# A change to a kernel

A Trainium2 kernel in raw Bass. Each change is traced through the code before it is run; then its result is given, and at the end why.

## The inputs

From the reference program:

~~~python
kernel_name = 'mk_audio_tower_d2_tok_audfeat256_r4_0c0dd4'
~~~

The reference program's inputs, by name, type and shape:

~~~text
x: float32 [64, 375, 16]
L0_tok_W: float32 [64, 256]
L0_tok_b: float32 [64]
L0_tok_gamma: float32 [64]
L0_tok_beta: float32 [64]
L0_attn_Wq: float32 [64, 64]
L0_attn_Wk: float32 [32, 64]
L0_attn_Wv: float32 [32, 64]
L0_attn_Wo: float32 [64, 64]
L0_ffn_gate_w: float32 [64, 8]
L0_ffn_gate_b: float32 [8]
L0_ffn_W1: float32 [8, 64, 128]
L0_ffn_b1: float32 [8, 128]
L0_ffn_W2: float32 [8, 128, 64]
L0_ffn_b2: float32 [8, 64]
L1_attn_x_mix: float32 [6, 64]
L1_attn_W_r: float32 [64, 64]
L1_attn_W_k: float32 [64, 64]
L1_attn_W_v: float32 [64, 64]
L1_attn_W_o: float32 [64, 64]
L1_attn_A_w: float32 [64, 64]
L1_attn_B_w: float32 [64, 64]
L1_attn_b_w: float32 [64]
L1_attn_A_a: float32 [64, 64]
L1_attn_B_a: float32 [64, 64]
L1_attn_b_a: float32 [64]
L1_attn_A_g: float32 [64, 128]
L1_attn_B_g: float32 [128, 64]
L1_attn_k_k: float32 [64]
L1_attn_k_a: float32 [64]
L1_attn_r_k: float32 [64]
L1_attn_gn_w: float32 [64]
L1_attn_gn_b: float32 [64]
L1_ffn_route_id: int32 [64]
L1_ffn_Wi: float32 [128, 64]
L1_ffn_bi: float32 [128]
L1_ffn_Wr: float32 [2, 16, 128, 128]
L1_ffn_br: float32 [2, 16, 128]
L1_ffn_Ws: float32 [2, 1, 128, 128]
L1_ffn_bs: float32 [2, 1, 128]
L1_ffn_Wo: float32 [64, 128]
L1_ffn_bo: float32 [64]
~~~

## The kernel

This version passes the check below. Parts that the changes do not touch are left out, as marked.

~~~python
import numpy as np
import concourse.bass as bass
from concourse import mybir
from contextlib import ExitStack
B, S_IN, F_IN = 64, 375, 16
PATCH, STRIDE, D = 16, 8, 64
T = (S_IN - PATCH) // STRIDE + 1
NH, NKV, HD = 8, 4, 8
E, HID = 8, 128
NR = 16
NL = 2
C = 4
PP = B // 2 // C
W = PP * T
LEVELS = (2, 4, 8, 16)
DECAY = -0.6065306597126334
SS_SCALE = 2.0 ** 20
NEG = -1.0e30
GROUPS = [
    [("tokA", 64), ("tokB", 64), ("mean", 128), ("vecs", 36)],
    [("wq", 128), ("wqr", 128), ("wk", 128), ("wkr", 128), ("wv", 2 * NKV * HD), ("cosq", T), ("sinq", T),
     ("cosk", T), ("sink", T), ("headmask", NH), ("identf", 128), ("wo", 128)],
    [("gw", 2 * E), ("gb", E), ("desc", E), ("b1", E), ("w1", E * HID), ("w2", E * D), ("b2", 128)],
    [("Wr", 128), ("Wk", 128), ("Wvf", 128), ("Aw", 128), ("Bw", 128), ("Aa", 128), ("Ba", 128),
     ("Ag", 128), ("Bg", 64), ("Wo", 128), ("reset", W), ("mask4", 4 * T), ("maskL", T), ("negm1", T),
     ("negm1T", T), ("eye2", 2 * T), ("levels", len(LEVELS) * 2 * T), ("row32", 1)],
    [("Wi", 128), ("Ws", NL * 128), ("WoT", 64), ("Rb", NL * 128)],
]
COL, GROUP_OF, N_CONST = {}, {}, 0
GROUP_RANGE = []
for _g, _names in enumerate(GROUPS):
    _start = N_CONST
    for _n, _w in _names:
        COL[_n] = (N_CONST, _w)
        GROUP_OF[_n] = _g
        N_CONST += _w
    GROUP_RANGE.append((_start, N_CONST))
VECS = ["tok_b", "gamma", "beta", "b_w", "b_a", "k_k", "k_a", "r_k", "gn_w", "gn_b", "bi", "bo",
        "eps_ln", "eps_gn", "zero", "ten_ln2", "mix0", "mix1", "mix2", "mix3", "mix4", "mix5", "eidx", "shared",
        "cw_mid", "cw_low", "rb_mid", "rb_low", "feat0", "feat1", "tok0", "tok1", "tok", "early0", "early1"]
H_, N_ = 0, W
def slot(i):
    return i * W
QBD_, KX_, VD_ = 5 * W, 8 * W, 16 * W
PB_ = VD_ + PP * 2 * NKV * 18
PT_ = PB_ + 512
XT_ = PT_ + 512
CH = T + 1
M4_, L_, TT_, U_, Y_ = slot(11), slot(9), slot(3), slot(19), slot(3)
KR_, X_, VT_, LT_, TB_, SA_ = ((slot(1), slot(17)), (slot(5), slot(7)), (slot(1), slot(17)), (slot(10), slot(15)),
                               (slot(5), slot(7)), (slot(5), slot(19)))
WG1_ = slot(19) + PP * D
ARENA = WG1_ + 2 * PP * 128
CW_ = slot(13) + 160
SEMS = """rb_steps r_steps g_steps cst0 cst1 cst2 cst3 cst4 cst_bf ids psum0 init oneka rb_split
r_id r_oh wsI wsum
tok_mm tok_y h0 ln_mean ln_xc ln_sq ln_var ln_log ln_rs ln_out
q_mm q_mul q_sum q_bd k_mm k_mul k_sum kx v_mm vd s_mm s_max s_sub s_exp pt_mm pt_ev pv_mm o_rec att
attT_mm attT wo_mm h1
gate_mm g_sub g_exp cw cwT_mm c_hi c_r c_mid cwT b2_mm b2_add
hid_mm gelu y_mm cwb y_mul acc
delta xi xa xi_late rk_mm rk vw_mm vw aw_mm aw_aa aw_sg ab_mm ab g_hid g_sig gg_mm gg cs ep em kk0 kk_sq kk_mm kk_cl kk_ln kk_rs
kk bt0 bt tk kp kt kr1 krr krb bon0 bon_mm bon vt_mm vt vd_hi
m_mm m_ev lv1 tt1 ltb ttb lt32 sab x_mm x_ev t_mm t_ev u_mm u_ev y_mm2 y_ev z_mm z_ev w_mm sa o_mm o_ev
gn_a bonb gn_g ro_mm h3 f_mm f_relu r_mm r_relu fo_mm fo out_done""".split()
LNS = ["lt", "l1", "l2", "l3", "gn", "l4"]
SEMS += [f"x{c}" for c in range(C)] + [f"wg{l}_{c}" for l in range(NL) for c in range(C)]
LAG = 2
def schedule():
    order = []
    def stage(*steps):
        for name, i in steps:
            order.extend((name, i, c) for c in range(C))
    def norm(k):
        stage(("mean", k), ("var", k))
    stage(("tok", 0))
    norm(0)
    norm(1)
    stage(("q", 0), ("k", 0), ("v", 0), ("s", 0), ("e", 0))
    units = [(i, c) for i in range(PP) for c in range(C)]
    for n in range(len(units) + LAG):
        if n < len(units):
            i, c = units[n]
            order.append(("t", i, c))
            if i < PP - 1:
                order.append(("s", i + 1, c))
        if n >= LAG:
            i, c = units[n - LAG]
            order.append(("pv", i, c))
        if 1 <= n <= len(units):
            i, c = units[n - 1]
            if i < PP - 1:
                order.append(("e", i + 1, c))
    stage(("attT", 0), ("wo", 0))
    norm(2)
    stage(("gate", 0))
    order.append(("top2", 0, 0))
    stage(("hid", 0), ("cwT", 0), ("cw2", 0), ("b2", 0), ("y", 0))
    for i in range(1, E):
        stage(("hid", i), ("y", i))
    norm(3)
    for c in range(C + 1):
        if c < C:
            order += [("mixes", 0, c), ("rk", 0, c)]
        if c:
            order.append(("vw", 0, c - 1))
    stage(("aw", 0), ("ab", 0), ("gh", 0), ("gg", 0), ("kk", 0), ("bon", 0), ("kb", 0), ("m", 0), ("m", 1),
          ("vt", 0))
    for i in range(len(LEVELS)):
        stage(("lx", i), ("lt", i))
    stage(("u", 0), ("y2", 0), ("z", 0), ("w", 0), ("o", 0))
    norm(4)
    stage(("ro", 0))
    norm(5)
    stage(("f", 0), ("r", 0), ("r", 1), ("fo", 0))
    return order
ORDER = schedule()
COUNT = {}
for _name, _i, _c in ORDER:
    COUNT[_name, _i, _c] = 1 + sum(1 for key in COUNT if key[0] == _name)
def audio_tower(nc, xT, consts, masks_bf, route, wr, out):
    fp32, bf16, i32 = mybir.dt.float32, mybir.dt.bfloat16, mybir.dt.int32
    ALU, ACT, AX = mybir.AluOpType, mybir.ActivationFunctionType, mybir.AxisListType
    ctx = ExitStack()
    with ctx:
        def sb(name, shape, dt):
            return ctx.enter_context(nc.sbuf_tensor(name, shape, dt))
        sem = {n: ctx.enter_context(nc.semaphore(n)) for n in SEMS}
        K = sb("K", [128, N_CONST], fp32)
        KB = sb("KB", [128, 128 + T + E * 128], bf16)
        arena = sb("arena", [128, C, ARENA], fp32)
        WG0 = sb("WG0", [128, B, 128], fp32)
        rid = sb("rid", [1, B], i32)
        ride = sb("ride", [1, B], i32)
        ridb = sb("ridb", [3 * (NR + 1), B], i32)
        oneh = sb("oneh", [3 * (NR + 1), B], bf16)
        rb_split = sb("rb_split", [3 * (NR + 1), 2, NL * 128], bf16)
        smax = sb("smax", [128, C, NH], fp32)
        orec = sb("orec", [128, C, NH], fp32)
        oneka = sb("oneka", [128, 1], fp32)
        PS = ctx.enter_context(nc.psum_tensor("PS", [128, 2 * C, 512], fp32))
        def k(name, lo=0, hi=None, p0=0, p1=128):
            o, w = COL[name]
            return K[p0:p1, o + lo:o + (w if hi is None else hi)]
        def vec(name):
            o = COL["vecs"][0] + VECS.index(name)
            return K[:, o:o + 1]
        def a(c, off, n=W, p0=0, p1=128):
            return arena[p0:p1, c, off:off + n]
        def pair(ap, t=T):
            return ap.rearrange("q (p t) -> q p t", t=t)
        def bank(c, b, n=W, lo=0, p0=0, p1=128):
            return PS[p0:p1, 2 * c + b, lo:lo + n]
        def both(c, n=W):
            return PS[:, 2 * c:2 * c + 2, 0:n]
        def over_pairs(ap, n=PP):
            return ap.unsqueeze(1).broadcast_to([ap.shape[0], n, ap.shape[1]])
        def half(c, off, j, lo, n, rows=T):
            return arena[64 * j:64 * j + rows, c, off + lo:off + lo + n]
        def halves(ap):
            return ap.rearrange("q (b w) -> q b w", b=2)
        def to_bank(c, b, n, j, i, rows):
            return PS[64 * j:64 * j + rows, 2 * c + b, n * i:n * i + n]
        def m2(c):
            return a(c, M4_, 4 * W).rearrange("q (p u t) -> q p u t", u=4, t=T)[:, :, 2, :]
        def values_of(c, hh):
            vd = a(c, VD_, PP * 2 * NKV * 18, 64 * hh, 64 * hh + 64)
            to = vd.rearrange("q (p j g u) -> q p j g u", j=2, g=NKV, u=18)[:, :, :, :, 9 * hh:9 * hh + HD]
            ones = vd.rearrange("q (r u) -> q r u", u=18)[:, :, 9 * hh + HD]
            return to, ones, [bank(c, j, PP * NKV * HD, 0, 64 * hh, 64 * hh + 64).rearrange(
                "q (p g d) -> q p g d", g=NKV, d=HD) for j in range(2)]
        def gate(r, n=C * PP * E):
            return a(0, slot(14) + C * PP * E * r, n)
        def part_bf(c, i):
            return a(c, slot(i), W // 2).bitcast(bf16)
        rtmp = a(0, ARENA - 4 * B, 4 * B, 0, 1).rearrange("q (r b) -> q r b", b=B)
        identb, maskb, selb = KB[:, 0:128], KB[:, 128:128 + T], KB[:, 128 + T:]
        LN_EXP = "natural_log_exp_and_others"
        NORM_SLOTS = {p: (slot(2), slot(3)) for p in LNS}
# ... lines 180 to 182 left out
        def _(sp):
            def load_consts(g):
                lo, hi = GROUP_RANGE[g]
                sp.dma_start(K[:, lo:hi], consts[:, lo:hi]).then_inc(sem[f"cst{g}"], 16)
# ... lines 187 to 196 left out
            for l in range(NL):
                for c in range(C):
                    if l == 1:
                        sp.wait_ge(sem["h1"], c + 1)
                    for j in range(2):
                        for i in range(PP):
                            b = 32 * j + PP * c + i
                            e = sp.value_load(ride[0:1, b:b + 1], min_val=0, max_val=NR)
                            n = PP * j + i
                            dst = WG0[:, 2 * PP * c + n, :] if l == 0 else a(c, WG1_ + 128 * n, 128)
                            sp.dma_start(dst, wr[:, bass.ds(e * 128 + l * (NR + 1) * 128, 128)]).then_inc(
                                sem[f"wg{l}_{c}"], 16)
# ... lines 209 to 213 left out
        def _(pool):
# ... lines 215 to 219 left out
            def shared_plus_identity():
                pool.wait_ge(sem["cst4"], 16)
                pool.wait_ge(sem["cst1"], 16)
                for l in range(NL):
                    ws = k("Ws", 128 * l, 128 * l + 128)
                    g.tensor_tensor(ws, ws, k("identf"), ALU.add).then_inc(sem["wsI"], 1)
            def add_shared(l, c):
                pool.wait_ge(sem["wsI"], l + 1)
                pool.wait_ge(sem[f"wg{l}_{c}"], 16 * 2 * PP)
                w = WG0[:, 2 * PP * c:2 * PP * (c + 1), :] if l == 0 else a(c, WG1_, 2 * PP * 128).rearrange(
                    "q (b n) -> q b n", n=128)
                shared = k("Ws", 128 * l, 128 * l + 128).unsqueeze(1).broadcast_to([128, 2 * PP, 128])
                g.tensor_tensor(w, w, shared, ALU.add).then_inc(sem["wsum"], 1)
            for name, i, c in ORDER:
# ... lines 234 to 249 left out
                elif name == "y":
                    pool.wait_ge(sem["y_mul"], n)
                    if i:
                        pool.wait_ge(sem["acc"], COUNT["y", i - 1, c])
                    g.tensor_tensor(a(c, H_), a(c, H_), a(c, slot(3 + i % 2)), ALU.add).then_inc(sem["acc"], 1)
                elif name == "mixes":
                    pool.wait_ge(sem["xa"], n)
# ... lines 257 to 283 left out
        def _(act):
            s = nc.scalar
            loaded = [None]
            def tables(name):
                if loaded[0] != name:
                    s.preload_act_table_set(name)
                    loaded[0] = name
            tables(LN_EXP)
            act.wait_ge(sem["cst0"], 16)
            for name, i, c in ORDER:
# ... lines 294 to 299 left out
                    act.wait_ge(sem["ln_xc"], n)
                    s.activation(a(c, sq), a(c, xc), ACT.Square).then_inc(sem["ln_sq"], 1)
                elif name == "var":
                    sq = NORM_SLOTS[LNS[i]][1]
                    tables(LN_EXP)
                    act.wait_ge(sem["ln_var"], n)
                    s.activation(a(c, sq), bank(c, 1), ACT.Ln,
                                 bias=vec("eps_gn" if LNS[i] == "gn" else "eps_ln")).then_inc(sem["ln_log"], 1)
                    act.wait_ge(sem["ln_log"], n)
                    s.activation(a(c, sq), a(c, sq), ACT.Exp, scale=-0.5).then_inc(sem["ln_rs"], 1)
                elif name == "q":
                    if c == 0:
                        act.wait_ge(sem["init"], C)
                    act.wait_ge(sem["q_sum"], n)
                    for j in range(2):
                        r0, r1 = 64 * j, 64 * j + 64
                        qb = a(c, QBD_, PP * 128, r0, r1).rearrange("q (p t) -> q p t", t=128)
                        last = s.copy(qb[:, :, 64 * j:64 * j + T], pair(a(c, slot(2), W, r0, r1)))
                    last.then_inc(sem["q_bd"], 1)
                elif name == "v":
                    act.wait_ge(sem["v_mm"], n)
                    to, ones, source = values_of(c, 1)
                    s.copy(ones, vec("tok")[64:128, :].broadcast_to([64, PP * 2 * NKV]))
                    for j in range(2):
                        last = s.activation(to[:, :, j], source[j], ACT.Copy, scale=vec("tok")[64:128, :])
                    last.then_inc(sem["vd_hi"], 1)
                elif name == "e":
                    pb = a(c, PB_, 512).rearrange("q (h t) -> q h t", t=64)[:, :, 0:T]
                    tables(LN_EXP)
                    act.wait_ge(sem["s_sub"], COUNT["s", i, c])
                    s.activation(pb, pb, ACT.Exp).then_inc(sem["s_exp"], 1)
                elif name == "t":
                    act.wait_ge(sem["pt_mm"], n)
                    s.copy(a(c, PT_, 512).rearrange("q (r t) -> q r t", t=64)[:, :, 0:T],
                           bank(c, 1, 512).rearrange("q (r t) -> q r t", t=64)[:, :, 0:T]).then_inc(sem["pt_ev"], 1)
                elif name == "attT":
                    act.wait_ge(sem["attT_mm"], n)
                    s.copy(a(c, slot(4)), bank(c, 0)).then_inc(sem["attT"], 1)
                elif name == "top2":
                    tables(LN_EXP)
                    act.wait_ge(sem["g_sub"], n)
                    s.activation(gate(0), gate(0), ACT.Exp).then_inc(sem["g_exp"], 1)
                elif name == "cwT":
                    act.wait_ge(sem["cwT_mm"], n)
                    s.copy(part_bf(c, 10), bank(c, 1)).then_inc(sem["c_hi"], 1)
                elif name == "cw2":
                    act.wait_ge(sem["c_r"], n)
                    s.copy(part_bf(c, 11), a(c, slot(5))).then_inc(sem["c_mid"], 1)
                elif name == "hid":
                    tables("gelu_and_others")
                    act.wait_ge(sem["hid_mm"], n)
                    s.activation(halves(a(c, slot(6), 2 * W)), both(c), ACT.Gelu,
                                 bias=k("b1", i, i + 1)).then_inc(sem["gelu"], 1)
                elif name == "y":
                    act.wait_ge(sem["y_mm"], n)
                    s.copy(a(c, slot(8)), bank(c, 1)).then_inc(sem["cwb"], 1)
                elif name == "mixes":
                    act.wait_ge(sem["delta"], n)
                    for u in (4, 5):
                        last = s.activation(a(c, slot(3 + u)), a(c, slot(2)), ACT.Copy, scale=vec(f"mix{u}"))
                    last.then_inc(sem["xa"], 1)
                elif name == "rk":
                    act.wait_ge(sem["rk_mm"], n)
                    s.copy(halves(a(c, slot(9), 2 * W)), both(c)).then_inc(sem["rk"], 1)
                elif name == "vw":
                    tables("sigmoid_and_others")
                    act.wait_ge(sem["vw_mm"], n)
                    s.copy(a(c, slot(11)), bank(c, 0))
                    s.activation(a(c, slot(12)), bank(c, 1), ACT.Tanh).then_inc(sem["vw"], 1)
                    act.wait_ge(sem["kk0"], n)
                    s.activation(a(c, slot(4)), a(c, slot(3)), ACT.Square).then_inc(sem["kk_sq"], 1)
                elif name == "aw":
                    tables("sigmoid_and_others")
                    act.wait_ge(sem["aw_mm"], n)
                    s.activation(a(c, slot(14)), bank(c, 1), ACT.Sigmoid, bias=vec("b_w")).then_inc(sem["aw_sg"], 1)
                elif name == "ab":
                    tables("sigmoid_and_others")
                    act.wait_ge(sem["ab_mm"], n)
                    s.activation(a(c, slot(15)), bank(c, 0), ACT.Sigmoid, bias=vec("b_a")).then_inc(sem["ab"], 1)
                elif name == "gh":
                    tables("sigmoid_and_others")
                    act.wait_ge(sem["g_hid"], n)
                    s.activation(halves(a(c, slot(16), 2 * W)), both(c), ACT.Sigmoid).then_inc(sem["g_sig"], 1)
                elif name == "gg":
                    act.wait_ge(sem["gg_mm"], n)
                    s.copy(a(c, slot(16)), bank(c, 0)).then_inc(sem["gg"], 1)
                elif name == "kk":
                    tables(LN_EXP)
                    act.wait_ge(sem["cs"], n)
                    s.activation(a(c, slot(13)), a(c, slot(12)), ACT.Exp, scale=DECAY).then_inc(sem["ep"], 1)
                    act.wait_ge(sem["kp"], n)
                    s.activation(a(c, slot(14)), a(c, slot(12)), ACT.Exp, scale=-DECAY).then_inc(sem["em"], 1)
                    act.wait_ge(sem["kk_cl"], n)
                    s.activation(a(c, slot(4)), a(c, slot(4)), ACT.Ln, scale=SS_SCALE).then_inc(sem["kk_ln"], 1)
                    act.wait_ge(sem["kk_ln"], n)
                    s.activation(a(c, slot(4)), a(c, slot(4)), ACT.Exp, scale=-0.5,
                                 bias=vec("ten_ln2")).then_inc(sem["kk_rs"], 1)
                elif name == "kb":
                    act.wait_ge(sem["krr"], n)
                    for j in range(2):
                        kr = a(c, KR_[j], 2 * W).rearrange("q (p u t) -> q p u t", u=2, t=T)
                        last = s.activation(kr[:, :, 1, :], pair(a(c, slot(12))), ACT.Copy, scale=vec(f"feat{j}"))
                    last.then_inc(sem["krb"], 1)
                elif name == "m":
                    act.wait_ge(sem["m_ev"], n)
                    p0, p1 = i * PP // 2, (i + 1) * PP // 2
                    for j in range(2):
                        last = s.activation(pair(a(c, LT_[j]))[:, p0:p1], m2(c)[:, p0:p1], ACT.Copy, scale=vec(f"tok{j}"))
                    last.then_inc(sem["ltb"], 1)
# ... lines 409 to 424 left out
                elif name == "u":
                    act.wait_ge(sem["u_mm"], n)
                    s.copy(a(c, U_, 512), bank(c, 0, 512)).then_inc(sem["u_ev"], 1)
                elif name == "y2":
                    act.wait_ge(sem["ttb"], n)
                    act.wait_ge(sem["y_mm2"], n)
                    s.copy(a(c, Y_, 512), bank(c, 1, 512)).then_inc(sem["y_ev"], 1)
                elif name == "z":
                    act.wait_ge(sem["z_mm"], n)
# ... lines 434 to 437 left out
                elif name == "o":
                    act.wait_ge(sem["o_mm"], n)
                    s.copy(a(c, slot(9)), bank(c, 0)).then_inc(sem["o_ev"], 1)
                elif name == "f":
                    act.wait_ge(sem["f_mm"], n)
                    s.activation(halves(a(c, slot(2), 2 * W)), both(c), ACT.Relu, bias=vec("bi")).then_inc(sem["f_relu"], 1)
                elif name == "r":
                    act.wait_ge(sem["r_mm"], n)
                    s.activation(halves(a(c, slot(4 if i == 0 else 2), 2 * W)), both(c), ACT.Relu).then_inc(
                        sem["r_relu"], 1)
        @block.vector
        def _(dve):
# ... lines 450 to 485 left out
            for name, i, c in ORDER:
                n = COUNT[name, i, c]
                if name == "mean":
                    src = slot(9) if LNS[i] == "gn" else H_
                    dve.wait_ge(sem["ln_mean"], n)
                    v.tensor_tensor(a(c, NORM_SLOTS[LNS[i]][0]), a(c, src), bank(c, 0),
                                    ALU.subtract).then_inc(sem["ln_xc"], 1)
                elif name == "var":
                    xc, sq = NORM_SLOTS[LNS[i]]
                    dst = xc if LNS[i] in ("lt", "gn") else N_
                    dve.wait_ge(sem["ln_rs"], n)
                    v.tensor_tensor(a(c, dst), a(c, xc), a(c, sq), ALU.mult).then_inc(sem["ln_out"], 1)
# ... lines 498 to 516 left out
                elif name in ("q", "k"):
                    if c == 0:
                        dve.wait_ge(sem["cst1"], 16)
                    d0, d1 = (slot(2), slot(3)) if name == "q" else (slot(4), PT_)
                    dve.wait_ge(sem[f"{name}_mm"], n)
                    v.tensor_tensor(pair(a(c, d0)), pair(bank(c, 0)), over_pairs(k(f"cos{name}")), ALU.mult)
# ... lines 523 to 555 left out
                elif name == "top2":
                    dve.wait_ge(sem["cst2"], 16)
                    dve.wait_ge(sem["gate_mm"], C)
                    steps = [0]
                    def step(instruction):
                        steps[0] += 1
                        instruction.then_inc(sem["g_steps"], 1)
                        dve.wait_ge(sem["g_steps"], steps[0])
                    def rows(r):
                        return gate(r).rearrange("q (r e) -> q r e", e=E)
                    def chunks(ap):
                        return ap.rearrange("q (c p e) -> q c p e", c=C, e=E)
                    def wide(ap):
                        return ap.unsqueeze(2).broadcast_to([128, C * PP, E])
                    prob, equal, first, rest = rows(0), rows(1), rows(2), rows(3)
                    top = gate(4, C * PP)
                    desc = k("desc").unsqueeze(1).broadcast_to([128, C * PP, E])
                    logits = PS.rearrange("q (c b) n -> q c b n", b=2)[:, :, 0, 0:small].rearrange(
                        "q c (p e) -> q c p e", e=E)
                    step(v.tensor_tensor(chunks(gate(0)), logits,
                                         k("gb").unsqueeze(1).unsqueeze(1).broadcast_to([128, C, PP, E]), ALU.add))
                    step(v.tensor_reduce(top, prob, AX.X, ALU.max))
                    v.tensor_tensor(prob, prob, wide(top), ALU.subtract).then_inc(sem["g_sub"], 1)
                    dve.wait_ge(sem["g_exp"], 1)
                    step(v.tensor_reduce(top, prob, AX.X, ALU.add))
                    step(v.reciprocal(top, top))
                    step(v.tensor_tensor(prob, prob, wide(top), ALU.mult))
                    for source, taken in ((prob, first), (rest, equal)):
                        step(v.tensor_reduce(top, source, AX.X, ALU.max))
                        step(v.tensor_tensor(equal, source, wide(top), ALU.is_equal))
                        step(v.tensor_tensor(equal, equal, desc, ALU.mult))
                        step(v.tensor_reduce(top, equal, AX.X, ALU.max))
                        step(v.tensor_tensor(taken, equal, wide(top), ALU.is_equal))
                        if taken is first:
                            step(v.scalar_tensor_tensor(out=rest, in0=first, scalar=-2.0, in1=prob, op0=ALU.mult,
                                                        op1=ALU.add))
                    step(v.tensor_tensor(equal, equal, first, ALU.add))
                    for cc in range(C):
                        def thrice(r):
                            return gate(r)[:, cc * small:(cc + 1) * small].rearrange(
                                "q (p e) -> q p e", e=E).unsqueeze(2).broadcast_to([128, PP, 3, E])
                        v.tensor_tensor(a(cc, CW_, 3 * small).rearrange("q (p r e) -> q p r e", r=3, e=E), thrice(1),
                                        thrice(0), ALU.mult).then_inc(sem["cw"], 1)
                elif name == "cwT":
                    dve.wait_ge(sem["c_hi"], n)
                    v.scalar_tensor_tensor(out=a(c, slot(5)), in0=part_bf(c, 10), scalar=vec("cw_mid"), in1=bank(c, 1),
                                           op0=ALU.mult, op1=ALU.add).then_inc(sem["c_r"], 1)
                elif name == "cw2":
                    dve.wait_ge(sem["c_mid"], n)
                    v.scalar_tensor_tensor(out=part_bf(c, 12), in0=part_bf(c, 11), scalar=vec("cw_low"),
                                           in1=a(c, slot(5)), op0=ALU.mult, op1=ALU.add).then_inc(sem["cwT"], 1)
                elif name == "b2":
                    dve.wait_ge(sem["b2_mm"], n)
                    v.tensor_tensor(a(c, H_), a(c, H_), bank(c, 0), ALU.add).then_inc(sem["b2_add"], 1)
                elif name == "y":
                    dve.wait_ge(sem["cwb"], n)
                    if i >= 2:
                        dve.wait_ge(sem["acc"], COUNT["y", i - 2, c])
                    v.tensor_tensor(a(c, slot(3 + i % 2)), bank(c, 0), a(c, slot(8)), ALU.mult).then_inc(sem["y_mul"], 1)
                elif name == "rk":
                    if c == 0:
                        dve.wait_ge(sem["cst3"], 16)
                        dve.wait_ge(sem["oneka"], 1)
                    dve.wait_ge(sem["rk"], n)
                    v.tensor_scalar(a(c, slot(3)), a(c, slot(10)), vec("k_k"), None, ALU.mult).then_inc(sem["kk0"], 1)
                elif name == "aw":
                    dve.wait_ge(sem["aw_mm"], n)
                    v.tensor_copy(a(c, slot(13)), bank(c, 0)).then_inc(sem["aw_aa"], 1)
                    dve.wait_ge(sem["aw_sg"], n)
                    v.tensor_tensor_scan(a(c, slot(12)), k("reset"), a(c, slot(14)), 0.0, ALU.mult,
                                         ALU.add).then_inc(sem["cs"], 1)
                elif name == "gh":
                    dve.wait_ge(sem["ab"], n)
                    dve.wait_ge(sem["cs"], n)
                    v.tensor_scalar(a(c, slot(14)), a(c, slot(15)), vec("k_a"), oneka[:], ALU.mult,
                                    ALU.add).then_inc(sem["tk"], 1)
                    dve.wait_ge(sem["tk"], n)
                    v.tensor_tensor(a(c, slot(10)), a(c, slot(10)), a(c, slot(14)), ALU.mult).then_inc(sem["kp"], 1)
                elif name == "gg":
                    dve.wait_ge(sem["g_hid"], n)
                    dve.wait_ge(sem["kp"], n)
                    v.scalar_tensor_tensor(out=a(c, slot(8)), in0=a(c, slot(9)), scalar=vec("r_k"), in1=a(c, slot(10)),
                                           op0=ALU.mult, op1=ALU.mult).then_inc(sem["bon0"], 1)
                elif name == "kk":
                    dve.wait_ge(sem["kk_mm"], n)
                    v.tensor_scalar(a(c, slot(4)), bank(c, 1), float(D), 1e-24, ALU.mult,
                                    ALU.max).then_inc(sem["kk_cl"], 1)
                elif name == "kb":
                    dve.wait_ge(sem["em"], n)
                    v.tensor_tensor(a(c, slot(7)), a(c, slot(10)), a(c, slot(14)), ALU.mult).then_inc(sem["kt"], 1)
                    dve.wait_ge(sem["kk_rs"], n)
                    v.tensor_tensor(a(c, slot(3)), a(c, slot(3)), a(c, slot(4)), ALU.mult).then_inc(sem["kk"], 1)
                    dve.wait_ge(sem["kk"], n)
                    for j in range(2):
                        kr = a(c, KR_[j], 2 * W).rearrange("q (p u t) -> q p u t", u=2, t=T)
                        v.scalar_tensor_tensor(out=kr[:, :, 0, 1:T], in0=pair(a(c, slot(3)))[:, :, 1:T],
                                               scalar=vec(f"feat{j}"), in1=pair(a(c, slot(13)))[:, :, 0:T - 1],
                                               op0=ALU.mult, op1=ALU.mult)
                        last = v.tensor_scalar(kr[:, :, 0, 0:1], pair(a(c, slot(3)))[:, :, 0:1], vec(f"feat{j}"), None,
                                               ALU.mult)
                    last.then_inc(sem["kr1"], 1)
                elif name == "bon":
                    dve.wait_ge(sem["bon_mm"], n)
                    v.scalar_tensor_tensor(out=a(c, slot(8)), in0=bank(c, 1), scalar=float(D), in1=a(c, slot(11)),
                                           op0=ALU.mult, op1=ALU.mult).then_inc(sem["bon"], 1)
                elif name == "m":
                    dve.wait_ge(sem["m_mm"], n)
                    src = PS[:, 2 * c:2 * c + 2, 0:10 * T].rearrange("q b (i u) -> q b i u", u=5 * T)
                    m4 = a(c, M4_ + i * 2 * W, 2 * W).rearrange("q (b i u) -> q b i u", b=2, u=4 * T)
                    lm = a(c, L_ + i * (W // 2), W // 2).rearrange("q (b i u) -> q b i u", b=2, u=T)
                    v.tensor_tensor(m4, src[:, :, :, 0:4 * T],
                                    k("mask4").unsqueeze(1).unsqueeze(1).broadcast_to([128, 2, 2, 4 * T]),
# ... lines 668 to 678 left out
                elif name == "lt":
                    dve.wait_ge(sem["t_mm"], n)
                    if i < len(LEVELS) - 1:
                        tt = halves(a(c, TT_, 2 * W))
                        v.tensor_tensor(tt, tt, both(c), ALU.subtract).then_inc(sem["t_ev"], 1)
                    else:
                        tt = a(c, TT_, 2 * W).rearrange("q (p u t) -> q p u t", u=2, t=T)[:, :, 1, :]
                        v.tensor_tensor(tt, tt, pair(bank(c, 1)), ALU.subtract).then_inc(sem["t_ev"], 1)
# ... lines 687 to 699 left out
        def _(pe):
            def mm(o, l, r, start=True, stop=True):
                return nc.tensor.matmul(o, l, r, start=start, stop=stop)
            def m4(c, p, u):
                return a(c, M4_ + (4 * p + u) * T, T)
            def tt(c, p, u):
                return a(c, TT_ + (2 * p + u) * T, T)
# ... lines 707 to 709 left out
            for name, i, c in ORDER:
# ... lines 711 to 718 left out
                elif name == "mean":
                    ready = {"lt": ("tok_y", c + 1), "l1": ("h0", c + 1), "l2": ("h1", c + 1),
                             "l3": ("acc", COUNT["y", E - 1, c]), "gn": ("o_ev", c + 1), "l4": ("h3", c + 1)}[LNS[i]]
                    pe.wait_ge(sem[ready[0]], ready[1])
                    src = slot(9) if LNS[i] == "gn" else H_
                    mm(bank(c, 0), k("mean"), a(c, src)).then_inc(sem["ln_mean"], 1)
                elif name == "var":
# ... lines 726 to 744 left out
                elif name == "s":
                    pe.wait_ge(sem["kx"], n)
                    if i == 0:
                        if c == 0:
                            pe.wait_ge(sem["cst_bf"], 16)
                        pe.wait_ge(sem["vd_hi"], c + 1)
                        pe.wait_ge(sem["q_bd"], c + 1)
                        pe.wait_ge(sem["vd"], c + 1)
                    else:
                        pe.wait_ge(sem["s_sub"], COUNT["s", i - 1, c])
                    mm(bank(c, 0).rearrange("q (h t) -> q h t", t=T), identb,
                       maskb.unsqueeze(1).broadcast_to([128, NH, T]), stop=False)
                    mm(bank(c, 0), a(c, QBD_ + 128 * i, 128), a(c, KX_ + i * W), start=False).then_inc(sem["s_mm"], 1)
                elif name == "t":
                    pe.wait_ge(sem["s_exp"], COUNT["e", i, c])
                    if i:
                        pe.wait_ge(sem["att"], COUNT["pv", i - 1, c])
                    for g in range(NKV):
                        last = nc.tensor.transpose(bank(c, 1, 128, 128 * g), a(c, PB_ + 128 * g, 128), k("identf"))
                    last.then_inc(sem["pt_mm"], 1)
                elif name == "pv":
                    pe.wait_ge(sem["pt_ev"], COUNT["t", i, c])
                    for g in range(NKV):
                        for j in range(2):
                            last = mm(bank(c, 1, 18, 128 * g + T, 64 * j, 64 * j + T),
                                      a(c, PT_ + 128 * g + 64 * j, T, 0, 64 + T),
                                      a(c, VD_ + ((i * 2 + j) * NKV + g) * 18, 18, 0, 64 + T))
                    last.then_inc(sem["pv_mm"], 1)
                elif name == "attT":
                    pe.wait_ge(sem["att"], COUNT["pv", PP - 1, c])
                    for p, j in pairs:
                        last = mm(bank(c, 0, T, p * T, 64 * j, 64 * j + 64), a(c, slot(2) + p * D, D),
                                  k("identf", 64 * j, 64 * j + T))
                    last.then_inc(sem["attT_mm"], 1)
                elif name == "wo":
                    pe.wait_ge(sem["attT"], n)
                    mm(bank(c, 1), k("wo"), a(c, slot(4))).then_inc(sem["wo_mm"], 1)
                elif name == "gate":
                    if c == 0:
                        pe.wait_ge(sem["cst2"], 16)
                    pe.wait_ge(sem["ln_out"], COUNT["var", 2, c])
                    for p, j in pairs:
                        last = mm(to_bank(c, 0, E, j, p, T), a(c, N_ + p * T, T), k("gw", j * E, j * E + E))
                    last.then_inc(sem["gate_mm"], 1)
                elif name == "cwT":
                    pe.wait_ge(sem["cw"], n)
                    pe.wait_ge(sem["gelu"], COUNT["hid", 0, c])
                    for p, j in pairs:
                        last = mm(to_bank(c, 1, T, j, p, 3 * E), a(c, CW_ + 3 * p * E, 3 * E), k("identf", 64 * j, 64 * j + T))
                    last.then_inc(sem["cwT_mm"], 1)
                elif name == "b2":
                    pe.wait_ge(sem["c_r"], n)
                    mm(bank(c, 0), k("b2"), a(c, slot(5))).then_inc(sem["b2_mm"], 1)
                elif name == "hid":
                    if i == 0:
                        pe.wait_ge(sem["g_steps"], 1)
                    else:
                        pe.wait_ge(sem["y_mul"], COUNT["y", i - 1, c])
                    for j in range(2):
                        last = mm(bank(c, j), k("w1", i * HID, i * HID + HID, 64 * j, 64 * j + 64), half(c, N_, j, 0, W, 64))
                    last.then_inc(sem["hid_mm"], 1)
                elif name == "y":
                    if i == 0:
                        pe.wait_ge(sem["cwT"], n)
                        pe.wait_ge(sem["b2_add"], n)
                    pe.wait_ge(sem["gelu"], n)
                    for j in range(2):
                        mm(bank(c, 0, W, 0, 64 * j, 64 * j + 64), k("w2", i * D, i * D + D), a(c, slot(6 + j)))
                    mm(bank(c, 1), selb[:, i * 128:i * 128 + 128], part_bf(c, 12)).then_inc(sem["y_mm"], 1)
                elif name == "rk":
                    if c == 0:
                        pe.wait_ge(sem["cst3"], 16)
                    pe.wait_ge(sem["xi"], 4 * n)
                    mm(bank(c, 0), k("Wr"), a(c, slot(3)))
                    mm(bank(c, 1), k("Wk"), a(c, slot(5))).then_inc(sem["rk_mm"], 1)
                elif name == "vw":
                    pe.wait_ge(sem["rk"], n)
                    mm(bank(c, 0), k("Wvf"), a(c, slot(6)))
                    mm(bank(c, 1), k("Aw"), a(c, slot(4))).then_inc(sem["vw_mm"], 1)
                elif name == "aw":
                    pe.wait_ge(sem["xi_late"], n)
                    pe.wait_ge(sem["vw"], n)
                    mm(bank(c, 0), k("Aa"), a(c, slot(7)))
                    mm(bank(c, 1), k("Bw"), a(c, slot(12))).then_inc(sem["aw_mm"], 1)
                elif name == "ab":
                    pe.wait_ge(sem["aw_aa"], n)
                    mm(bank(c, 0), k("Ba"), a(c, slot(13))).then_inc(sem["ab_mm"], 1)
                elif name == "gh":
                    pe.wait_ge(sem["ab"], n)
                    pe.wait_ge(sem["aw_sg"], n)
                    for j in range(2):
                        last = mm(bank(c, j), k("Ag", 0, 128, 64 * j, 64 * j + 64), half(c, slot(8), j, 0, W, 64))
                    last.then_inc(sem["g_hid"], 1)
                elif name == "gg":
                    pe.wait_ge(sem["g_sig"], n)
                    for j in range(2):
                        last = mm(bank(c, 0, W, 0, 64 * j, 64 * j + 64), k("Bg"), a(c, slot(16 + j)))
                    last.then_inc(sem["gg_mm"], 1)
                elif name == "kk":
                    pe.wait_ge(sem["kk_sq"], n)
                    mm(bank(c, 1), k("mean"), a(c, slot(4))).then_inc(sem["kk_mm"], 1)
                elif name == "bon":
                    pe.wait_ge(sem["bon0"], n)
                    pe.wait_ge(sem["kk_cl"], n)
                    mm(bank(c, 1), k("mean"), a(c, slot(8))).then_inc(sem["bon_mm"], 1)
                elif name == "m":
                    if i == 0:
                        for ready in ("bt", "kt", "krb", "kr1", "bon"):
                            pe.wait_ge(sem[ready], COUNT["kk", 0, c])
                    else:
                        pe.wait_ge(sem["m_ev"], COUNT["m", 0, c])
                    for q in range(PP // 2):
                        p = i * PP // 2 + q
                        kt, bt = a(c, slot(7) + p * T, T), a(c, slot(5) + p * T, T)
                        for u in range(3):
                            for j in range(2):
                                kr = KR_[j] + 2 * p * T
                                l, r = [(kt, a(c, kr, 2 * T)), (bt, a(c, kr, 2 * T)), (a(c, kr, T), bt)][u]
                                col = (q % 2) * 5 * T + 2 * T * u
                                last = mm(PS[64 * j:64 * j + T, 2 * c + q // 2, col:col + (1 if u == 2 else 2) * T], l, r)
                    last.then_inc(sem["m_mm"], 1)
                elif name == "vt":
# ... lines 867 to 870 left out
                elif name == "lx":
                    if i == 0:
                        pe.wait_ge(sem["tt1"], COUNT["m", 1, c])
                        pe.wait_ge(sem["ltb"], COUNT["m", 1, c])
                        pe.wait_ge(sem["vt"], COUNT["vt", 0, c])
                    else:
                        pe.wait_ge(sem["t_ev"], COUNT["lt", i - 1, c])
                    for p, j in pairs:
                        last = mm(to_bank(c, 0, T, j, p, T), a(c, LT_[j] + p * T, T), tt(c, p, 0))
                    last.then_inc(sem["x_mm"], 1)
                elif name == "lt":
                    pe.wait_ge(sem["x_ev"], n)
                    for p in range(PP):
                        if i < len(LEVELS) - 1:
# ... lines 885 to 888 left out
                            for j in range(2):
                                last = mm(PS[64 * j:64 * j + T, 2 * c + p // 4, lo + T:lo + 2 * T],
                                          a(c, X_[j] + p * T, T), tt(c, p, 1))
                        else:
                            for j in range(2):
                                last = mm(to_bank(c, 1, T, j, p, T), a(c, X_[j] + p * T, T), tt(c, p, 1))
# ... lines 895 to 939 left out
                elif name == "r":
                    if i == 0:
                        pe.wait_ge(sem["f_relu"], c + 1)
                    else:
                        pe.wait_ge(sem["r_relu"], COUNT["r", 0, c])
                    pe.wait_ge(sem["wsum"], n)
                    src = slot(2 if i == 0 else 4)
                    for j in range(2):
                        mm(pair(bank(c, j)), rb_split[:, 1, 128 * i:128 * i + 128],
                           oneh[:, 32 * j + PP * c:32 * j + PP * c + PP].unsqueeze(2).broadcast_to([3 * (NR + 1), PP, T]),
                           stop=False)
                    for j in range(2):
                        for p in range(PP):
                            b = PP * j + p
                            for lo in range(0, 128, 64):
                                w = WG0[:, 2 * PP * c + b, lo:lo + 64] if i == 0 else a(c, WG1_ + 128 * b + lo, 64)
                                last = mm(bank(c, j, T, p * T, lo, lo + 64), w, a(c, src + j * W + p * T, T), start=False,
                                          stop=(p == PP - 1))
# ... lines 958 to 963 left out
def shape_constants():
# ... lines 965 to 969 left out
    cos = np.tile(np.cos(emb).T, (2 * NH, 1)).astype(np.float32)
    sin = np.tile(np.sin(emb).T, (2 * NH, 1)).astype(np.float32)
    sign = np.tile(np.where(np.arange(HD) < HD // 2, -1.0, 1.0), 2 * NH)[:, None].astype(np.float32)
# ... lines 973 to 980 left out
    z["desc"] = np.tile(float(E) - np.arange(E)[None, :], (128, 1))
    z["reset"] = np.tile((np.arange(W) % T != 0)[None, :], (128, 1))
# ... lines 983 to 998 left out
def kernel(**inputs):
# ... lines 1000 to 1005 left out
    def bd(m):
        o = np.zeros((128, 2 * m.shape[1]), np.float32)
        o[:64, :m.shape[1]] = m
        o[64:, m.shape[1]:] = m
        return o
    def dup(m):
        return np.concatenate([m, m], 0)
# ... lines 1013 to 1016 left out
    cst.update(
        tokA=wt[:, :128].T, tokB=wt[:, 128:].T, wq=bd(wq.T), wqr=bd(wq[rot].T), wk=bd(wk.T), wkr=bd(wk[rot].T),
        wv=bd(inp["L0_attn_Wv"].T), wo=bd(inp["L0_attn_Wo"].T), gw=bd(inp["L0_ffn_gate_w"]),
        gb=np.tile(inp["L0_ffn_gate_b"][None], (128, 1)), b1=inp["L0_ffn_b1"].T,
        w1=dup(inp["L0_ffn_W1"].transpose(1, 0, 2).reshape(D, -1)),
        w2=inp["L0_ffn_W2"].transpose(1, 0, 2).reshape(HID, -1),
        Wr=bd(inp["L1_attn_W_r"]), Wk=bd(inp["L1_attn_W_k"]), Wvf=bd(inp["L1_attn_W_v"]),
        Aw=bd(inp["L1_attn_A_w"]), Bw=bd(inp["L1_attn_B_w"]), Aa=bd(inp["L1_attn_A_a"]), Ba=bd(inp["L1_attn_B_a"]),
        Ag=dup(inp["L1_attn_A_g"]), Bg=inp["L1_attn_B_g"], Wo=bd(inp["L1_attn_W_o"]),
        Wi=dup(inp["L1_ffn_Wi"].T), Ws=inp["L1_ffn_Ws"][:, 0].transpose(2, 0, 1).reshape(128, -1),
        WoT=inp["L1_ffn_Wo"].T)
    b2 = np.zeros((128, 128), np.float32)
    b2[0:E, 0:64] = inp["L0_ffn_b2"]
    b2[64:64 + E, 64:128] = inp["L0_ffn_b2"]
    rb = np.zeros((128, NL * 128), np.float32)
    for part in range(3):
        at = part * (NR + 1)
        rb[at:at + NR] = inp["L1_ffn_br"].transpose(1, 0, 2).reshape(NR, -1)
        rb[at + NR] = inp["L1_ffn_bs"][:, 0].reshape(-1)
    cst["b2"], cst["Rb"] = b2, rb
    vecs = np.zeros((128, 36), np.float32)
    cols = dict(tok_b=inp["L0_tok_b"], gamma=inp["L0_tok_gamma"], beta=inp["L0_tok_beta"], b_w=inp["L1_attn_b_w"],
# ... lines 1039 to 1072 left out
    args = [nc.dram_tensor(n, v.shape, _mybir.dt.from_np(v.dtype), kind="ExternalInput").ap() for n, v in arrays.items()]
    args.append(nc.dram_tensor("out", (128, C * W), _mybir.dt.float32, kind="ExternalOutput").ap())
# ... lines 1075 to 1079 left out
~~~

## The check

Each version is built for the chip and then run in the instruction-level simulator with its race detector on. The run must end, and the outputs must be finite and agree with the reference within bounds. A version can fail by a data race, a semaphore race, a deadlock, NaN or inf, wrong values, a read of memory that it has not written, or a refusal by the build. The simulator fills memory that was never written with NaN and refuses most reads of bytes that still belong to an earlier tile.

## Change 1, to the kernel above

~~~diff
--- before.py
+++ after.py
@@ -58,7 +58,7 @@
 q_mm q_mul q_sum q_bd k_mm k_mul k_sum kx v_mm vd s_mm s_max s_sub s_exp pt_mm pt_ev pv_mm o_rec att
 attT_mm attT wo_mm h1
 gate_mm g_sub g_exp cw cwT_mm c_hi c_r c_mid cwT b2_mm b2_add
-hid_mm gelu y_mm cwb y_mul acc
+hid_mm gelu y_mm cwb_mm cwb y_mul acc
 delta xi xa xi_late rk_mm rk vw_mm vw aw_mm aw_aa aw_sg ab_mm ab g_hid g_sig gg_mm gg cs ep em kk0 kk_sq kk_mm kk_cl kk_ln kk_rs
 kk bt0 bt tk kp kt kr1 krr krb bon0 bon_mm bon vt_mm vt vd_hi
 m_mm m_ev lv1 tt1 ltb ttb lt32 sab x_mm x_ev t_mm t_ev u_mm u_ev y_mm2 y_ev z_mm z_ev w_mm sa o_mm o_ev
@@ -95,9 +95,9 @@
     norm(2)
     stage(("gate", 0))
     order.append(("top2", 0, 0))
-    stage(("hid", 0), ("cwT", 0), ("cw2", 0), ("b2", 0), ("y", 0))
+    stage(("hid", 0), ("cwT", 0), ("cw2", 0), ("b2", 0), ("cb", 0), ("y", 0))
     for i in range(1, E):
-        stage(("hid", i), ("y", i))
+        stage(("cb", i), ("hid", i), ("y", i))
     norm(3)
     for c in range(C + 1):
         if c < C:
@@ -350,9 +350,9 @@
                     act.wait_ge(sem["hid_mm"], n)
                     s.activation(halves(a(c, slot(6), 2 * W)), both(c), ACT.Gelu,
                                  bias=k("b1", i, i + 1)).then_inc(sem["gelu"], 1)
-                elif name == "y":
-                    act.wait_ge(sem["y_mm"], n)
-                    s.copy(a(c, slot(8)), bank(c, 1)).then_inc(sem["cwb"], 1)
+                elif name == "cb":
+                    act.wait_ge(sem["cwb_mm"], n)
+                    s.copy(a(c, slot(8 + i % 2)), bank(c, 1)).then_inc(sem["cwb"], 1)
                 elif name == "mixes":
                     act.wait_ge(sem["delta"], n)
                     for u in (4, 5):
@@ -608,10 +608,12 @@
                     dve.wait_ge(sem["b2_mm"], n)
                     v.tensor_tensor(a(c, H_), a(c, H_), bank(c, 0), ALU.add).then_inc(sem["b2_add"], 1)
                 elif name == "y":
-                    dve.wait_ge(sem["cwb"], n)
+                    dve.wait_ge(sem["y_mm"], n)
+                    dve.wait_ge(sem["cwb"], COUNT["cb", i, c])
                     if i >= 2:
                         dve.wait_ge(sem["acc"], COUNT["y", i - 2, c])
-                    v.tensor_tensor(a(c, slot(3 + i % 2)), bank(c, 0), a(c, slot(8)), ALU.mult).then_inc(sem["y_mul"], 1)
+                    v.tensor_tensor(a(c, slot(3 + i % 2)), bank(c, 0), a(c, slot(8 + i % 2)),
+                                    ALU.mult).then_inc(sem["y_mul"], 1)
                 elif name == "rk":
                     if c == 0:
                         dve.wait_ge(sem["cst3"], 16)
@@ -800,17 +802,23 @@
                         pe.wait_ge(sem["g_steps"], 1)
                     else:
                         pe.wait_ge(sem["y_mul"], COUNT["y", i - 1, c])
+                        pe.wait_ge(sem["cwb"], COUNT["cb", i, c])
                     for j in range(2):
                         last = mm(bank(c, j), k("w1", i * HID, i * HID + HID, 64 * j, 64 * j + 64), half(c, N_, j, 0, W, 64))
                     last.then_inc(sem["hid_mm"], 1)
+                elif name == "cb":
+                    if i == 0:
+                        pe.wait_ge(sem["cwT"], n)
+                    else:
+                        pe.wait_ge(sem["cwb"], COUNT["cb", i - 1, c])
+                    mm(bank(c, 1), selb[:, i * 128:i * 128 + 128], part_bf(c, 12)).then_inc(sem["cwb_mm"], 1)
                 elif name == "y":
                     if i == 0:
-                        pe.wait_ge(sem["cwT"], n)
                         pe.wait_ge(sem["b2_add"], n)
-                    pe.wait_ge(sem["gelu"], n)
-                    for j in range(2):
-                        mm(bank(c, 0, W, 0, 64 * j, 64 * j + 64), k("w2", i * D, i * D + D), a(c, slot(6 + j)))
-                    mm(bank(c, 1), selb[:, i * 128:i * 128 + 128], part_bf(c, 12)).then_inc(sem["y_mm"], 1)
+                    pe.wait_ge(sem["gelu"], COUNT["hid", i, c])
+                    for j in range(2):
+                        last = mm(bank(c, 0, W, 0, 64 * j, 64 * j + 64), k("w2", i * D, i * D + D), a(c, slot(6 + j)))
+                    last.then_inc(sem["y_mm"], 1)
                 elif name == "rk":
                     if c == 0:
                         pe.wait_ge(sem["cst3"], 16)
~~~

### Trace

1. Hunks in order.
   - SEMS gains `cwb_mm`.
   - `schedule()` adds a step "cb": `("b2", 0), ("cb", 0), ("y", 0)`, then per i `("cb", i), ("hid", i), ("y", i)`.
   - ACT: branch "y" becomes "cb". It waits `cwb_mm` and copies bank(c,1) to slot(8 + i%2), so slot 9 is newly used.
   - DVE "y": waits `y_mm` and `cwb`, reads bank(c,0) and slot(8 + i%2).
   - PE "hid" gains a `cwb` wait for i>0. PE "cb" is new and writes bank(c,1) from `selb` and `part_bf(c, 12)`. PE "y" loses that matmul and the `cwT` wait, and its `gelu` wait is renumbered.

2. Sizes and counts. T = (375-16)//8+1 = 45, PP = 8, W = 360, C = 4. COUNT["cb", i, c] = 4i+c+1, since "cb" runs in stages i = 0..7, each over c = 0..3. The same formula holds for "hid" and "y". So `COUNT["hid", i, c]` equals the old `n`, and the `gelu` target does not change in value. `cwb` is incremented only by ACT, in ORDER, and `cwb_mm` only by PE, in ORDER. A value 4i+c+1 can be met by one increment only. The printed names come to 156 semaphores with the new one, below the 256 that the Trainium skill's overview gives per core, of which some are reserved.

3. Is `part_bf(c, 12)` written before cb(0) reads it? PE at i=0 does `pe.wait_ge(sem["cwT"], n)` with n = c+1. DVE "cw2" writes `out=part_bf(c, 12)` and increments `cwT` once per c in order. For i ≥ 1 PE has already passed that wait in its own order. The stage ("cw2", 0) stands before ("cb", 0), so the writer does not sit behind the reader. Closed by the cwT wait.

4. Bank 1, first trip, chunk c. PE order is hid(0), cwT, b2, cb(0), y(0). hid(0) writes both banks, and cwT on PE waits `gelu` for hid(0). DVE "cwT" reads bank 1 for `c_r`, ACT reads it for `c_hi`. cb(0) waits `cwT`, which DVE raises after `c_mid`, which ACT raises after `c_r`, which follows `c_hi`. Both readers of bank 1 have finished. No collision here.

5. Bank 1, second trip. PE cb(1,c) waits `cwb` ≥ 0·4+c+1, so ACT's copy of cb(0,c) is finished. PE hid(1,c) then waits `y_mul` ≥ c+1 (bank 0 read by DVE) and `cwb` ≥ 4+c+1 (bank 1 copied by ACT for cb(1,c)). It therefore overwrites neither bank under a reader.

6. Bank 1, middle trip: does cb(2,c) overwrite hid(1,c)'s half in bank 1 while Gelu reads it? The branch cb(2) itself waits only `cwb` of cb(1), which precedes hid(1), so that wait does not order Gelu. PE order, however, is hid(1), y(1), cb(2), and y(1,c) contains `pe.wait_ge(sem["gelu"], COUNT["hid", i, c])` with value 4+c+1. Waits on PE stop everything behind them, and y(1) for all c stands before cb(2,0). Gelu on bank 1 is done. Same for cb(7) through y(6), and cb(1) through y(0) with gelu ≥ c+1.

7. Bank 0. y(0,c) waits `b2_add` ≥ c+1, so DVE's read of the b2 product is finished. y(i,c) waits gelu for hid(i,c), so bank 0 is free of ACT. DVE reads it after `y_mm`, incremented on the last of two matmuls (j=1). The tensor engine page says matmuls complete in program order, so this covers j=0. hid(i+1,c) waits `y_mul`. While DVE reads bank 2c, PE's cb(i+1) writes bank 2c+1 and ACT reads 2c+1 after `cwb_mm`: different banks, which the PSUM page allows.

8. The buffers slot 8 / slot 9 as a ring of two. ACT cb(2,c) writes slot 8. Has DVE y(0,c) finished reading it? ACT order is cb(1), hid(1), cb(2). ACT hid(1,c) waits `hid_mm` ≥ 4+c+1, and PE issued that matmul only after `y_mul` ≥ c+1. So the y(0,c) multiply is done. For cb(3,c) and slot 9: ACT hid(2,c) waits `hid_mm`, which follows `y_mul` for y(1,c). Last: cb(7) writes slot 9, and hid(6) follows y_mul of y(5). Closed for every i ≥ 2.

9. Slot 9's earlier and later owners. KX_ = 8W, so slots 8..15 held the attention keys; PE read them in "s", and those reads are behind `s_mm`, `s_sub`, `s_exp`, `att`, `h1` and the gate chain. From slot 6 up, beside the ring of slots 8 and 9 itself, the MoE phase uses slots 6,7 (gelu), 10,11,12 (bf16 parts), CW_ from slot(13)+160 for 192 columns up to 352 < 360, and gate rows from slot 14. None touches slot 9. Later, ACT "rk" writes slot(9) after `rk_mm`, which depends on `xi`, norm 3 and `acc` through y(7). Lines for `xi` are left out, but PE mean for "l3" visibly waits `acc` = COUNT["y", 7, c], after y_mul read slot 9.

10. What went with the removed ACT wait on `y_mm`? It ordered ACT's Gelu rewrite of slots 6,7 after PE read them. ACT hid(i+1,c) waits hid_mm, after y_mul(i,c), after DVE's `dve.wait_ge(sem["y_mm"], n)`. ACT "mixes" writes slots 7 and 8 after `delta`; norm 3 behind `acc` precedes it in the printed order, and slot 8's last reader is y(6). The order survives by another route.

11. Cycle search. PE cb(1,c) needs ACT cb(0,c), which needs PE cb(0,c) only. ACT cb(1,c) comes after all cb(0) and needs PE cb(1,c). PE hid(1,0) needs ACT cb(1,0) and DVE y(0,0); DVE y(0,0) needs y_mm and cwb 1, both available. ACT hid(1) comes after cb(1,3), whose PE half is issued before hid(1,0). DVE y(i≥2) needs Pool's `acc` for y(i-2), which needs y_mul for it. At i=7, the same edges with 29..32. Every edge points backward in ORDER, so no cycle appears.

12. Addend slots 3 and 4 are untouched, and DVE still waits `acc` for i-2. Accumulation flags: cb is one start/stop matmul in its own bank; the two y matmuls write separate quadrant pairs. Operands are the earlier ones: ACT PSUM fp32 read, DVE with a single PSUM input. At the end, var(3) writes bank 1, last held by hid(7), whose gelu PE waited for in y(7).

13. Values: bank 1 holds weight row i for expert i, and DVE y(i) uses slot(8 + i%2) filled by cb(i), awaited by `COUNT["cb", i, c]`. The product is the same as before.

14. Weighing: no fault has been found on any schedule. The riskiest new access is cb(i+1) overwriting bank 1 after Gelu's read; it is closed by PE's `gelu` wait in y(i,c), ahead in the same queue. The ring reuse of slot 8 is closed through `hid_mm`. The forecast is that the version passes.

Verdict before the run: it passes the check (chance of passing: 93 in 100).

### Result

The version passed the check. It also gave the right result on a Trainium2 chip.

## Why change 1 passed

A near version failed with a data race:

~~~text
PsumBankConflict: PSUM bank conflict (core 0): PE WRITE(PS) and the earlier Activation READ(PS) both use PSUM bank 1, partitions 0-31, and nothing orders them: the earlier instruction is Activation instruction #142 and engine PE is only synchronized with Activation instructions through #141.
Prior Instruction I-2573 : ACT TensorCopy wait:S[cwb_mm]>=1 out=[dt.float32@arena_set+2880:[[37600, 128], [1, 360]]] in=[dt.float32@PS_set+512:[[4096, 128], [1, 360]]]  update:S[cwb]++1
[cut]
~~~

From that version to this one:

~~~diff
--- before.py
+++ after.py
@@ -810,4 +810,6 @@
                     if i == 0:
                         pe.wait_ge(sem["cwT"], n)
+                    else:
+                        pe.wait_ge(sem["cwb"], COUNT["cb", i - 1, c])
                     mm(bank(c, 1), selb[:, i * 128:i * 128 + 128], part_bf(c, 12)).then_inc(sem["cwb_mm"], 1)
                 elif name == "y":
~~~

The weak place is PSUM bank 1 of each chunk. On the first trip it now passes from cb(0) straight to cb(1), with no `hid` product in it between the two. PE order is hid(0), cb(0), y(0), cb(1). y(0) waits only `b2_add` and `gelu` of hid(0), and neither shows that ACT's copy of cb(0) has ended. The line that holds is `pe.wait_ge(sem["cwb"], COUNT["cb", i - 1, c])`: cb(1,c) waits for `cwb` ≥ c+1.

The near version lacks exactly that `else` wait. Its message names the earlier read: an ACT copy with `wait:S[cwb_mm]>=1`, from `PS_set+512` (bank 1) to `arena_set+2880` (8·360, slot 8), so cb(0,0). The PE writer is not printed in full; likely it is the cb(1,0) matmul.

From i = 2 on the line repeats an order that already exists, because `pe.wait_ge(sem["cwb"], COUNT["cb", i, c])` in hid(i-1) has covered cb(i-1). Only hid(0) has no such wait, so i = 1 is the decisive trip. The rule, that two engines may not touch one bank and quadrant unordered, stands in the message and on the Trainium skill's PSUM page, which reports a hardware error there.

The trace in hindsight. The forecast was right. Step 5 decided it: "PE cb(1,c) waits `cwb` ≥ 0·4+c+1" is the very order that the near version lacks. The recount gives the same 156 semaphores, targets 4i+c+1, and 29..32 at i = 7. Step 14 names another access as riskiest, cb(i+1) after Gelu's read; that order is also real, through `gelu` in y(i,c). Steps 9, 10 and 12 rested partly on left-out lines (`xi`, `delta`, PE's "var"). The pass settles for the checker the doubts over slot 9 and over the waits that left with ACT's old `y_mm` wait, and the result on the chip was right too.

To carry over. When a matmul is moved ahead of its consumer into its own step, check for the first repeat that PE waits for the evacuation of the previous product from that bank. Later trips may be covered by a neighbouring step's wait that the first trip does not have.
